# A change to a kernel

A Trainium2 kernel in raw Bass. Each change is traced through the code before it is run; then its result is given, and at the end why.

## The inputs

The reference program's inputs, by name, type and shape:

~~~text
L0_attn_x: float32 [4, 1024, 128]
L0_attn_Wq: float32 [128, 128]
L0_attn_bq: float32 [128]
L0_attn_Wk: float32 [128, 128]
L0_attn_bk: float32 [128]
L0_attn_Wv: float32 [128, 128]
L0_attn_bv: float32 [128]
L0_attn_Wo: float32 [128, 128]
L0_attn_bo: float32 [128]
L0_attn_rel_key: float32 [256, 8]
L0_ffn_w1_w: float32 [512, 128]
L0_ffn_w1_s: float32 [512]
L0_ffn_w2_w: float32 [512, 128]
L0_ffn_w2_s: float32 [512]
L0_ffn_h1_w: float32 [512, 512]
L0_ffn_h1_s: float32 [512]
L0_ffn_h2_w: float32 [512, 512]
L0_ffn_h2_s: float32 [512]
L0_ffn_w3_w: float32 [128, 512]
L0_ffn_w3_s: float32 [128]
~~~

## The kernel

This version passes the check below. Parts that the changes do not touch are left out, as marked.

~~~python
import concourse.bass as bass
from concourse import mybir
from contextlib import ExitStack
F32 = mybir.dt.float32
F32R = mybir.dt.float32r
BF16 = mybir.dt.bfloat16
ALU = mybir.AluOpType
ACT = mybir.ActivationFunctionType
AX = mybir.AxisListType
B, S, E = 4, 1024, 128
HD, H = 8, 16
P = 256
HID = 512
TOK = B * S
BLK = 128
NB = S // BLK
HG = 4
UNITS = B * H // HG
PARTS = 3
ROWS = PARTS * PARTS * HD
KROWS = 96
EPS = 1e-5
SCALE = float(HD) ** -0.5
# ... lines 24 to 29 stand in the diff
    [(2, 2, 2, 0), (3, 3, 2, 2)],
    [(6, 6, 1, 0), (7, 7, 1, 1), (2, 6, 1, 2), (3, 7, 1, 3)],
    [(4, 4, 2, 0), (5, 5, 2, 2)],
    [(0, 5, 2, 0), (0, 3, 1, 2), (4, 7, 1, 3)],
# ... lines 34 to 42 left out
MOVED = {1: 0, 2: 2, 4: 4, NG - 1: 0}
FAR = [2 * i for i in range(8)]
NEAR = [2 * i + 3 for i in range(8)]
EVENW, ODDW = 16, 7
EVENB = 8 * EVENW + 2
TCOLS = 4 * BLK
SLOTS = 3
SCOLS = 2 * TCOLS
PBUFS = 4
UH = 2 * HG
NU = B * H // UH
HPS = HG // 2
# ... lines 55 to 57 left out
QB = UH * NB
RCH = SCOLS // QB
FILL = BLK // RCH
MCH = 2
MASKS = FILL // MCH
BG = H // HG
DROW = B * H * S
FC = 512
NC = S // FC
NT = FC // 128
NZ = 4
# ... lines 69 to 77 stand in the diff
    return isinstance(u, int) and u == 0
def ap(handle, offset, dims):
    return bass.AP(handle, offset, dims)
def wait_alone(eng, sem, value, passed):
    eng.wait_ge(sem, value)
    eng.sem_inc(passed, 1)
# ... lines 84 to 87 left out
def statistics(nc, dve, st, mv, rs, src, chain, at, alone):
# ... lines 89 to 91 left out
    wait_alone(dve, chain, at, alone)
# ... lines 93 to 95 left out
    dve.wait_ge(chain, at + 1)
    nc.vector.tensor_scalar(rs[:, :], mv[:, :, 1], EPS, None, ALU.add).then_inc(chain, 1)
def normalised(nc, dve, ffn, n, which, src):
    at = n * PRE + 6 + 5 * which
    dve.wait_ge(ffn.r_sd, n * 2 + which + 1)
    nc.vector.reciprocal(ffn.rs[:, :], ffn.rs[:, :]).then_inc(ffn.r_dv, 1)
    dve.wait_ge(ffn.r_dv, at)
    for t in range(NB):
        last = nc.vector.tensor_scalar(ffn.y[:, t, :], src[:, t, :], ffn.mv[:, t, 0:1], ffn.rs[:, t:t + 1],
                                       ALU.subtract, ALU.mult)
    last.then_inc(ffn.r_dv, 1)
def attention_ffn(nc, x, Wq, bq, Wk, bk, Wv, bv, Wo, bo, rel, w1, s1, w2, s2, h1, sh1, h2, sh2, w3, s3, out):
    with ExitStack() as ctx:
        ctx.enter_context(nc.allow_non_contiguous_dma(reason="small parameters"))
        build(nc, ctx, x, Wq, bq, Wk, bk, Wv, bv, Wo, bo, rel, w1, s1, w2, s2, h1, sh1, h2, sh2, w3, s3, out)
def build(nc, ctx, x, Wq, bq, Wk, bk, Wv, bv, Wo, bo, rel, w1, s1, w2, s2, h1, sh1, h2, sh2, w3, s3, out):
    def sb(name, shape, dt=F32, where=ctx):
        return where.enter_context(nc.sbuf_tensor(name, shape, dt))
    def ps(name, shape, where=ctx):
        return where.enter_context(nc.psum_tensor(name, shape, F32))
    def sem(name):
        return ctx.enter_context(nc.semaphore(name))
    q_dram = nc.dram_tensor("q_dram", [PARTS, HD, B * H, S], BF16, kind="Internal")
    qr_dram = nc.dram_tensor("qr_dram", [PARTS, HD, B * H, S], BF16, kind="Internal")
    k_dram = nc.dram_tensor("k_dram", [HD, PARTS, B * H, S], BF16, kind="Internal")
# ... lines 121 to 124 left out
    ident = sb("ident", [128, 128])
# ... lines 126 to 129 left out
    s1_c, s2_c, sh1_c, sh2_c = (sb(n, [128, HC]) for n in ("s1_c", "s2_c", "sh1_c", "sh2_c"))
    s3_c = sb("s3_c", [128, 1])
    WEIGHTS = [("w1", w1, HC, E), ("w2", w2, HC, E), ("h1", h1, HC, HID), ("h2", h2, HC, HID), ("w3", w3, 1, HID)]
    a_small = sem("a_small")
    a_wl = [sem(f"a_wl{n}") for n in range(len(WEIGHTS))]
    def load_weight(n):
        nc.sync.dma_start(ffn.nat[n][:, :, :], WEIGHTS[n][1].rearrange("(r p) c -> p r c", p=128)).then_inc(a_wl[n], 16)
    flags = sb("flags", [1, 2], mybir.dt.int32)
    operands = ExitStack()
    q_sb = [sb(f"q_sb{p}", [KROWS, HG * S], BF16, operands) for p in range(2)]
    ffn = First()
    ffn.loaded = a_wl
    rows = ExitStack()
    ffn.y = sb("y", [128, NB, 128], F32, rows)
    ffn.oT = sb("oT", [128, S], F32, rows)
    ffn.x1T_hi = sb("x1T_hi", [128, S], F32R, rows)
    ffn.x1_first = sb("x1_first", [128, NB, 128], F32, rows)
    rows.close()
    sb("y_room", [128, NB, 128], F32, rows)
    ffn.x1T_lo = sb("x1T_lo", [128, S], F32R, rows)
    rows.close()
    q_rows = sb("q_rows", [ROWS, UH * S], BF16, operands)
    k_sb = [sb(f"k_sb{p}", [KROWS, HG * S], BF16, operands) for p in range(2)]
    v_sb = [sb(f"v_sb{p}", [128, NB, HG * 32], F32, operands) for p in range(2)]
    even = ExitStack()
    even_b = sb("even_b", [128, EVENB * BLK], F32, even)
    even.close()
    one = ExitStack()
    wq_sb, wk_sb, wv_sb = (sb(n, [128, 128], F32, one) for n in ("wq_sb", "wk_sb", "wv_sb"))
    rel_n = sb("rel_n", [128, P // 128, HD], F32, one)
    pads = sb("pads", [128, 2, 512], BF16, one)
    rel_s = sb("rel_s", [HD, P], F32, one)
    rel_r = sb("rel_r", [HD, P], F32, one)
    rel_p = sb("rel_p", [HD, PARTS, P], BF16, one)
    x_all = sb("x_all", [128, TOK], F32, one)
    xh = sb("xh", [128, NB, 128], F32, one)
    stats = sb("stats", [128, NB, 6], F32, one)
# ... lines 167 to 180 stand in the diff
    hmask = sb("hmask", [128, 2 * GAP], F32, one)
    hneg = sb("hneg", [128, 2 * GAP], F32, one)
    k_ext = sb("k_ext", [128, 2], F32, one)
    k_sel = sb("k_sel", [128, 2, 2 * GAP], F32, one)
    gap_max = sb("gap_max", [128, B], F32, one)
    gap_one = sb("gap_one", [128, 1], F32, one)
# ... lines 187 to 192 stand in the diff
    q_turned = sb("q_turned", [128, PARTS, S], BF16, one)
# ... lines 194 to 200 stand in the diff
    s_gtr = sem("s_gtr")
    s_gs = sem("s_gs")
    s_gst = sem("s_gst")
    s_gld = sem("s_gld")
# ... lines 205 to 221 left out
    s_rst = sem("s_rst")
# ... lines 223 to 229 left out
    s_vst = sem("s_vst")
    s_every = sem("s_every")
    s_wabs, s_wany = sem("s_wabs"), sem("s_wany")
    s_qst, s_kst, s_mst = sem("s_qst"), sem("s_kst"), sem("s_mst")
# ... lines 234 to 242 left out
    sp = nc.sync
    def load_rows(u, half):
        width = S // 2
        for copy in range(PARTS):
            to = ap(q_rows, copy * (UH * S) + half * width, [[PARTS * UH * S, PARTS * HD], [S, UH], [1, width]])
            sp.dma_start(to, ap(qr_dram, u * (UH * S) + half * width,
                                [[DROW, PARTS * HD], [S, UH], [1, width]])).then_inc(t_qr[half], 16)
    def load_q(u, hg):
# ... lines 251 to 256 stand in the diff
        own = PARTS * HD
        for copy in range(PARTS):
            sp.dma_start(k_sb[hg][copy * own:(copy + 1) * own, :],
                         ap(k_dram, (u * 2 + hg) * (HG * S), [[DROW, own], [1, HG * S]])).then_inc(t_k[hg], 16)
    def turned_view(to, part):
        return to[:, part, :].rearrange("p (r i) -> p r i", i=NB)
    def untouched_view(got, part):
        return got[:, part, :].rearrange("p (i r) -> p r i", i=NB)
    def sync_one(sp):
        def tokens(b):
            sp.dma_start(x_all[:, b * S:(b + 1) * S].rearrange("p (t e) -> p t e", e=E),
                         ap(x.tensor, b * (S * E), [[E, 128], [128 * E, NB], [1, E]])).then_inc(s_xin, 16)
        tokens(0)
        sp.dma_start(rel_n[:, :, :], ap(rel.tensor, 0, [[HD, 128], [128 * HD, P // 128], [1, HD]])).then_inc(s_relt, 16)
        for dst, src in ((wq_sb[:, :], Wq), (wk_sb[:, :], Wk), (wv_sb[:, :], Wv)):
# ... lines 272 to 282 stand in the diff
        sp.wait_ge(s_gst, 32)
        sp.dma_start(g_ext[:, :], ap(gx_dram, 0, [[0, H], [3, HD], [1, 3]])).then_inc(s_gld, 16)
        sp.wait_ge(s_pool, 3)
        sp.dma_start(rel_w[0:ROWS, 0:P], ap(g_dram, 0, [[0, PARTS], [P, HD * PARTS], [1, P]])).then_inc(s_rw, 16)
        sp.dma_start(rel_w[0:ROWS, P:P + BLK],
                     ap(g_dram, 0, [[0, PARTS], [P, HD * PARTS], [1, BLK]])).then_inc(s_rw, 16)
# ... lines 289 to 292 left out
        for p in range(2):
            for rows, dst, which in ((ROWS + MPARTS, q_sb[p], 0), (ROWS, k_sb[p], 1)):
                n = KROWS - rows
                sp.dma_start(ap(dst, rows * (HG * S), [[HG * S, n], [512, HG * S // 512], [1, 512]]),
# ... lines 297 to 307 stand in the diff
        def store(b, to, rows, part, got, done):
            sp.dma_start(ap(to, rows[0] * part + b * (H * S), [[S, H], [rows[1], HD], [1, S]]),
                         got[:, part, :]).then_inc(done, 16)
        def turned(b, part):
            sp.wait_ge(s_turned, b * PARTS + part + 1)
            store(b, qr_dram, (HD * DROW, DROW), part, q_turned, s_rst)
# ... lines 314 to 325 stand in the diff
                store(b, k_dram, (DROW, PARTS * DROW), part, k_parts, s_kst)
                if not last:
                    turned(b, part)
        batches(batch)
        shift(B - 1)
        for part in range(PARTS):
            turned(B - 1, part)
        sp.wait_ge(s_qst, 16 * PARTS * B)
        sp.wait_ge(s_rst, 16 * PARTS * B)
        sp.wait_ge(s_kst, 16 * PARTS * B)
        sp.wait_ge(s_mst, 16 * B)
        sp.wait_ge(s_gap, B + 3)
    def gpsimd_one(pool):
# ... lines 339 to 341 left out
        step(nc.gpsimd.memset(ident[:, :], 0.0), 1)
        step(nc.gpsimd.affine_select(out=ident[:, :], in_=ident[:, :], compare_op=ALU.not_equal, fill=1.0,
                                     base=0, pattern=[[-1, 128]], channel_multiplier=1), 2)
        step(nc.gpsimd.memset(rel_w[64:KROWS, :], 0.0), 3)
        step(nc.gpsimd.memset(hmask[:, :], 1.0), 4)
        step(nc.gpsimd.affine_select(out=hmask[:, :], in_=hmask[:, :], compare_op=ALU.is_ge, fill=0.0,
                                     base=0, pattern=[[0, 2], [-HD, GAP]], channel_multiplier=1), 5)
        step(nc.gpsimd.affine_select(out=hmask[:, :], in_=hmask[:, :], compare_op=ALU.is_ge, fill=0.0,
                                     base=HD - 1, pattern=[[0, 2], [HD, GAP]], channel_multiplier=-1), 6)
        step(nc.gpsimd.memset(hneg[:, :], 0.0), 7)
        step(nc.gpsimd.memset(gap_one[:, :], 0.0), 8)
        nc.gpsimd.memset(pads[:, 0, :], 0.0)
        step(nc.gpsimd.memset(pads[:, 1, :], 1.0), 9)
        for p in range(2):
# ... lines 356 to 361 stand in the diff
                if b > 0 and part == 0:
                    pool.wait_ge(s_rst, 16 * PARTS * b)
                nc.gpsimd.tensor_copy(turned_view(q_turned, part), untouched_view(q_parts, part)).then_inc(s_turned, 1)
            if b == 1:
# ... lines 366 to 372 stand in the diff
        def layernorm(b, first, meanwhile=None):
            tile = lambda t: x_all[:, b * S + t * E:b * S + (t + 1) * E] if isinstance(b, int) \
                else x_all[:, bass.ds(b * S + t * E, E)]
            dve.wait_ge(s_xin, b * 16 + 16)
# ... lines 377 to 384 left out
            nc.vector.tensor_scalar(var_e[:, :], mv[:, :, 1], EPS, None, ALU.add).then_inc(s_ln, 1)
# ... lines 386 to 390 left out
            nc.vector.scalar_tensor_tensor(out=nmr[:, :], in0=mv[:, :, 0], scalar=-1.0, in1=rstd[:, :],
                                           op0=ALU.mult, op1=ALU.mult).then_inc(s_ln, 1)
            dve.wait_ge(s_ln, b * LNS + 5)
            if not first:
                dve.wait_ge(s_tr, b * 2)
            for t in range(NB):
                last = nc.vector.tensor_scalar(xh[:, t, :], tile(t), rstd[:, t:t + 1], nmr[:, t:t + 1],
                                               ALU.mult, ALU.add)
            last.then_inc(s_xh, 1)
        def gap(b):
            dve.wait_ge(s_u, b * 2 + 2)
            nc.vector.tensor_reduce(out=gap_max[GAP:GAP + H, bass.ds(b, 1)], in_=p_tr[GAP:GAP + H, :], op=ALU.max,
                                    axis=AX.X).then_inc(s_gap, 1)
        def shift_rest(b):
            dve.wait_ge(s_mneg, b * 2 + 2)
# ... lines 406 to 416 stand in the diff
        def low_k(b):
            dve.wait_ge(s_mid, b * 2 + 2)
            nc.vector.tensor_tensor(k_parts[:, 2, :], k_rest[:, :], k_parts[:, 1, :], ALU.subtract).then_inc(s_low, 1)
        def batch(b, first, last_batch):
            if not last_batch:
                layernorm(b + 1, False, None if first else lambda: gap(b - 1))
            else:
                gap(b - 1)
            if not first:
# ... lines 426 to 430 left out
            if first:
                dve.wait_ge(s_gld, 16)
            nc.vector.tensor_tensor(k_ext[:, :], k_ext[:, :], g_ext[:, 0:2], ALU.add).then_inc(s_kx, 1)
# ... lines 434 to 436 left out
            if not first:
                dve.wait_ge(s_u, b * 2)
            for e in range(2):
                last = nc.vector.tensor_scalar(k_sel[:, e, :], hmask[:, :], k_ext[:, e:e + 1], None, ALU.mult)
            last.then_inc(s_sel, 1)
            dve.wait_ge(s_qf, b + 1)
            nc.vector.scalar_tensor_tensor(out=own[:, :], in0=kf[:, :], scalar=g_ext[:, 2:3], in1=qf[:, :],
                                           op0=ALU.add, op1=ALU.mult).then_inc(s_own, 1)
# ... lines 445 to 455 left out
        rel_t = p_v[0:HD, 0:P]
# ... lines 457 to 464 left out
        dve.wait_ge(s_gs, 5)
        nc.vector.tensor_tensor(rel_r[:, :], rel_s[:, :], rel_p[:, 0, :], ALU.subtract).then_inc(s_gs, 1)
        dve.wait_ge(s_gs, 6)
        nc.vector.tensor_copy(rel_p[:, 1, :], rel_r[:, :]).then_inc(s_gs, 1)
# ... lines 469 to 475 stand in the diff
        batches(batch)
        dve.wait_ge(s_wabs, CHECKS)
        nc.vector.tensor_scalar(low_max[:, :], low_max[:, :], 0.0, None, ALU.is_gt).then_inc(s_wany, 1)
        gap(B - 1)
# ... lines 480 to 482 left out
        nc.vector.tensor_reduce(out=gap_one[GAP:GAP + H, :], in_=gap_max[GAP:GAP + H, :], op=ALU.max,
# ... lines 484 to 486 left out
        shift_rest(B - 1)
        low_q(B - 1)
        dve.wait_ge(s_gsum, 1)
# ... lines 490 to 495 stand in the diff
                dve.wait_ge(s_low, B * 2 - 1)
            nc.vector.tensor_copy(turned_view(q_turned, part), untouched_view(q_parts, part)).then_inc(s_turned, 1)
        dve.wait_ge(s_gap, B + 3)
        dve.wait_ge(s_low, B * 2)
    def scalar_one(act):
# ... lines 501 to 503 left out
        def transposed(b, first):
            if not first:
# ... lines 506 to 508 left out
                nc.scalar.activation(xT[:, j * 512:(j + 1) * 512], p_tr[:, j * 512:(j + 1) * 512],
                                     ACT.Identity).then_inc(s_xT, 1)
        def low_bits(i):
# ... lines 512 to 519 stand in the diff
        def batch(b, first, last_batch):
            if not first and not last_batch:
                root(b + 1)
            act.wait_ge(s_q, b + 1)
            if not first:
                act.wait_ge(s_rest, b * 2)
                act.wait_ge(s_u, b * 2)
            nc.scalar.activation(qf[:, :], p_q[:, :], ACT.Identity, bias=bq_c[:, 0:1]).then_inc(s_qf, 1)
            act.wait_ge(s_k, b + 1)
# ... lines 529 to 534 stand in the diff
            nc.scalar.activation(q_pos[:, :], qf[:, :], ACT.Relu).then_inc(s_pos, 1)
            if last_batch:
                for c in range(FIRST_BEFORE):
                    copy_act(act, "even", c)
            if not first:
                act.wait_ge(s_turned, b * PARTS)
                act.wait_ge(s_qst, b * (16 * PARTS))
                act.wait_ge(s_kst, b * (16 * PARTS))
            nc.scalar.activation(q_parts[:, 0, :], qf[:, :], ACT.Identity).then_inc(s_hi, 1)
            act.wait_ge(s_kf, b + 1)
            nc.scalar.activation(k_parts[:, 0, :], kf[:, :], ACT.Identity).then_inc(s_hi, 1)
            act.wait_ge(s_rest, b * 2 + 1)
# ... lines 547 to 567 stand in the diff
        act.wait_ge(s_vst, B)
    def tensor_one(pe):
        pe.wait_ge(s_pool, 2)
        def transposes(b, first):
# ... lines 572 to 574 left out
            elif not first:
# ... lines 576 to 578 left out
            for t in range(NB):
                last = nc.tensor.transpose(p_tr[:, t * 128:(t + 1) * 128], xh[:, t, :], ident[:, :])
                if t % 4 == 3:
                    last.then_inc(s_tr, 1)
        def project_qk(b, first):
            pe.wait_ge(s_xT, b * 2 + 2)
            for bank, w, done, left in ((p_q, wq_sb, s_q, s_qf), (p_k, wk_sb, s_k, s_kf)):
                if not first:
# ... lines 587 to 590 left out
                last.then_inc(done, 1)
        def project_v(b, first):
            if not first:
                pe.wait_ge(s_vst, b)
# ... lines 595 to 598 left out
        def bound(b):
# ... lines 600 to 602 left out
            for j in range(2):
                c = slice(j * 512, (j + 1) * 512)
# ... lines 605 to 607 left out
        def batch(b, first, last_batch):
# ... lines 609 to 638 left out
        nc.tensor.matmul(p_tr[0:1, 128:256], low_any[:, :], ident[:, :], start=True, stop=True).then_inc(s_gsum, 1)
# ... lines 640 to 642 left out
        pe.wait_ge(s_vst, B)
    pone.close()
    one.close()
    t_cd = sem("t_cd")
    t_ca = sem("t_ca")
    sync_far, gpsimd_far, tensor_far, vector_far = \
        largest_scores(nc, sem, ident, rel_w, flags, q_sb, q_dram, k_dram, m_dram, r_dram, [(t_ca, FILL)])
    two = ExitStack()
    even = ExitStack()
# ... lines 652 to 667 left out
    t_alone = sem("t_alone")
# ... lines 669 to 672 left out
    t_rel = sem("t_rel")
    t_far = sem("t_far")
    t_near = sem("t_near")
# ... lines 676 to 700 left out
    PARTS_OF = {3: [(0, 0, 1), (1, 0, 1)], 4: [(2, 0, 2)], 5: [(2, 2, 2)]}
# ... lines 702 to 711 left out
        hg, k = divmod(k, per)
# ... lines 713 to 717 left out
    def set_of(m):
        g, hg, _ = step(m * HPS)
        return g, hg
    def entries(u):
        got = []
        for k in range(STEPS):
            got.append(("scores", u * STEPS + k))
            if k in ODD_AT:
                got.append(("odd", u * FILL + ODD_AT[k]))
            if k in EVEN_AT and u < NU - 1:
                got.append(("even", (u + 1) * FILL + EVEN_AT[k]))
            if ffn_at(u, k) is not None:
                got.append(("ffn", ffn_at(u, k)))
        if u == NU - 1:
            got += [("ffn", FFN_AT[k]) for k in range(STEPS, LATEST + 1) if k in FFN_AT]
        return got
    SLOT_OF, BEFORE = {}, {}
    opening = [("even", c) for c in range(FILL)]
    for at, entry in enumerate(opening):
        SLOT_OF[entry] = 1 + at % 2
        BEFORE[entry] = opening[at - 2] if at >= 2 else None
    order = [e for u in range(NU) for e in entries(u)]
    for at, entry in enumerate(order):
        SLOT_OF[entry] = at % SLOTS
# ... lines 742 to 748 stand in the diff
    for at, (kind, c) in enumerate(fills):
        CA[kind, c] = sum(by_act(*e) for e in fills[:at + 1])
        CD[kind, c] = at + 1 - CA[kind, c]
    REL = {e: at + 1 for at, e in enumerate(fills)}
    def freed(eng, entry):
        before = BEFORE[entry]
# ... lines 755 to 770 left out
        else:
            eng.wait_ge(t_cd, CD[before])
    def room_free(eng, m):
        if m >= 2:
            eng.wait_ge(s_turned, PARTS * B)
            eng.wait_ge(s_qst, 16 * PARTS * B)
            eng.wait_ge(s_kst, 16 * PARTS * B)
        if m == 3:
            eng.wait_ge(s_mst, 16 * B)
    def filled(eng, entry):
        eng.wait_ge(t_cd, CD[entry])
        eng.wait_ge(t_ca, CA[entry])
    def fill_views(kind, c, slot):
        r = (c % FILL) * RCH
        got = p_s[slot][:, :].rearrange("p (r h i) -> p h i r", h=UH, i=NB)
        if kind == "odd":
            to = odd_b[:, :].rearrange("p (h i r) -> p h i r", h=UH, i=ODDW)
            return to[:, :, :, r:r + RCH], got[:, :, 1:, :]
        got = p_s[slot][:, :].rearrange("p (r q) -> p q r", q=QB)
        return ap(even_b, NEAR[0] * BLK + r, [[EVENB * BLK, 128], [2 * BLK, QB], [1, RCH]]), got
    def masks(pool, u, m):
        r = m * MCH * RCH
        filled(pool, ("even", u * FILL + (m + 1) * MCH - 1))
        blocks = [[EVENB * BLK, 128], [2 * BLK, QB], [1, MCH * RCH]]
        far, near = (ap(even_b, kind[0] * BLK + r, blocks) for kind in (FAR, NEAR))
        nc.gpsimd.affine_select(out=far, in_=near, compare_op=ALU.is_ge, fill=0.0, base=-1 - r,
                                pattern=[[0, QB], [-1, MCH * RCH]],
                                channel_multiplier=1).then_inc(t_far, 1)
        wait_alone(pool, t_far, u * MASKS + m + 1, t_alone)
        nc.gpsimd.affine_select(out=near, in_=near, compare_op=ALU.is_ge, fill=MASKED, base=r,
                                pattern=[[0, QB], [1, MCH * RCH]],
                                channel_multiplier=-1).then_inc(t_near, 1)
    def widen(pool, u, hg):
        if u > 0:
            pool.wait_ge(t_pv, u * SETS - (1 - hg) * (NG - EVEN))
        at = (u * 2 + hg) * (NB * 32)
        nc.gpsimd.tensor_copy(v_sb[hg][:, :, :].rearrange("p n (h d) -> p n h d", h=HG)[:, :, :, 0:HD],
                              vo_all[:, at:at + NB * 32].rearrange("p (n h d) -> p n h d", n=NB, h=HG)).then_inc(t_v, 1)
    def relative(pe, kind, c):
        entry = (kind, c)
        u = c // FILL
        if kind == "even" and c % (FILL // 2) == 0:
            half = (c % FILL) // (FILL // 2)
            if u == 0 or half == 0:
                pe.wait_ge(t_qr[0], 16 + u * (PARTS * 16))
            else:
                pe.wait_ge(t_qr[1], u * (PARTS * 16))
        freed(pe, entry)
        slot = p_s[SLOT_OF[entry]]
        q = q_rows[:, :].rearrange("k (h r i) -> k r h i", h=UH, i=NB)
        for x in range(RCH):
            r = (c % FILL) * RCH + x
            w0 = BLK - 1 - r if kind == "odd" else P - 1 - r
            last = nc.tensor.matmul(slot[:, x * QB:(x + 1) * QB], rel_w[0:ROWS, w0:w0 + BLK], q[:, r, :, :],
                                    start=True, stop=True)
        last.then_inc(t_rel, 1)
    def copy_act(act, kind, c):
        entry = (kind, c)
        u = c // FILL
# ... lines 830 to 833 left out
        act.wait_ge(t_rel, REL[entry])
        to, got = fill_views(kind, c, SLOT_OF[entry])
        nc.scalar.activation(to, got, ACT.Copy).then_inc(t_ca, 1)
    def sync_two(sp):
        for dst, src in [(wo_sb[:, :], Wo), (bo_b[:, :], ap(bo.tensor, 0, [[0, 128], [1, 128]])),
                         (s3_c[:, :], s3.rearrange("(p a) -> p a", a=1))] + \
                [(d[:, :], ap(v.tensor, 0, [[1, 128], [128, HC]]))
                 for d, v in ((s1_c, s1), (s2_c, s2), (sh1_c, sh1), (sh2_c, sh2))]:
            sp.dma_start(dst, src).then_inc(a_small, 16)
        for u in range(1, NU):
            for half in range(2):
                sp.wait_ge(t_rel, REL["odd", (u - 1) * FILL + (half + 1) * (FILL // 2) - 1])
                load_rows(u, half)
            for hg in range(2):
# ... lines 848 to 853 stand in the diff
        for w in range(4):
            load_weight(w)
        sp.wait_ge(ffn.w, 1)
        load_weight(4)
    def gpsimd_two(pool):
        for u in range(1, NU):
            for m in range(MASKS):
# ... lines 861 to 863 left out
        pool.wait_ge(t_rel, REL["odd", NU * FILL - 1])
        pool.wait_ge(t_o, B)
        nc.gpsimd.tensor_copy(ffn.y[:, :, :].rearrange("p n (g d) -> p n g d", g=BG),
                              vo_all[:, 0:NB * 128].rearrange("p (g n d) -> p n g d", g=BG, n=NB)).then_inc(ffn.r_oc, 1)
        pool.wait_ge(ffn.r_dv, 7)
        pool.wait_ge(ffn.r_x, 16)
        nc.gpsimd.tensor_tensor(ffn.x1_first[:, :, :], ffn.x1_first[:, :, :], ffn.y[:, :, :], ALU.add).then_inc(ffn.r_x1, 1)
    def tensor_two(pe):
        def scores(u, k):
            g, hg, hp = step(k)
            entry = ("scores", u * STEPS + k)
            if k in (0, EVEN * HPS):
                pe.wait_ge(t_k[hg], (u + 1) * (PARTS * 16))
                pe.wait_ge(t_q[hg], (u + 1) * 32)
            freed(pe, entry)
            slot = p_s[SLOT_OF[entry]]
            for x in range(2):
                h = hp * 2 + x
                for j, i, n, col in PIECES[g]:
                    c = x * TCOLS + col * BLK
                    at = h * S + i * BLK
                    last = nc.tensor.matmul(slot[:, c:c + n * BLK],
                                            k_sb[hg][:, h * S + j * BLK:h * S + (j + 1) * BLK],
                                            ap(q_sb[hg], at, [[HG * S, KROWS], [2 * BLK, n], [1, BLK]]),
                                            start=True, stop=True)
            last.then_inc(t_s, 1)
        def values(u, m):
# ... lines 891 to 905 left out
            for j, i, blocks, col in PIECES[g]:
                at = (i % 2) * TCOLS + (i // 2) * BLK
# ... lines 908 to 914 left out
        def outputs(u, hg):
            pe.wait_ge(t_acc, u * 2 + hg + 1)
            for n in range(NB):
                at = (n % 2) * TCOLS + (n // 2) * BLK
# ... lines 919 to 925 left out
        def prepare(i):
# ... lines 927 to 941 left out
            elif i == HIDDEN:
                pe.wait_ge(ffn.r_dv, PRE)
                for t in range(NB):
                    last = nc.tensor.transpose(slot[:, t * 128:(t + 1) * 128], ffn.y[:, t, :], ident[:, :])
                last.then_inc(ffn.r_xtr, NC)
            else:
                c = 0
                for w, k0, nk in PARTS_OF[i]:
                    pe.wait_ge(a_wl[w], 16)
                    for k in range(k0, k0 + nk):
                        for r in range(WEIGHTS[w][2]):
                            last = nc.tensor.transpose(slot[:, c:c + 128], ffn.nat[w][:, r, k * 128:(k + 1) * 128],
                                                       ident[:, :])
                            c += 128
                last.then_inc(ffn.w, 1)
        for u in range(NU):
            for k in range(STEPS):
                scores(u, k)
                if k in ODD_AT:
                    relative(pe, "odd", u * FILL + ODD_AT[k])
                if k in EVEN_AT and u < NU - 1:
                    relative(pe, "even", (u + 1) * FILL + EVEN_AT[k])
# ... lines 964 to 972 left out
    def vector_two(dve):
        def even_term(h, pos, dims):
            return ap(even_b, (h * EVENW + pos) * BLK, [[EVENB * BLK, 128], [EVENW * BLK, 2]] + dims)
# ... lines 976 to 979 left out
        def add(u, k):
            g, hg, hp = step(k)
            h = hg * HG + hp * 2
            n = u * STEPS + k
            slot = SLOT_OF["scores", n]
            if not BIASED[g]:
                return
            if k == HPS:
                dve.wait_ge(t_near, (u + 1) * MASKS)
            if k == ESTEPS + 2 * HPS:
                filled(dve, ("odd", u * FILL + FILL - 1))
            dve.wait_ge(t_s, n + 1)
            if g in MOVED:
                m = n // HPS
                if hp == 0 and m < PBUFS:
                    room_free(dve, m)
# ... lines 996 to 999 left out
                last = nc.vector.tensor_tensor(probs[m % PBUFS][:, hp * 2:hp * 2 + 2, :], columns(slot, 0, run), term,
                                               ALU.add)
            elif g < EVEN:
                run = [[2 * BLK, 2], [1, BLK]]
                cols = columns(slot, 0, [[BLK, 2], [1, BLK]])
                last = nc.vector.tensor_tensor(cols, cols, even_term(h, NEAR[6], run), ALU.add)
            else:
                run = [[1, 3 * BLK]]
                cols = columns(slot, 0, run)
                last = nc.vector.tensor_tensor(cols, cols, odd_term(h, 4, run), ALU.add)
            last.then_inc(t_add, 1)
        def copy_fill(kind, c):
            entry = (kind, c)
            u = c // FILL
# ... lines 1014 to 1017 left out
            dve.wait_ge(t_rel, REL[entry])
            to, got = fill_views(kind, c, SLOT_OF[entry])
            nc.vector.tensor_copy(to, got).then_inc(t_cd, 1)
        def sum_up(u, hg):
            dve.wait_ge(t_pv, u * SETS + (2 * EVEN + (hg + 1) * (NG - EVEN)))
            nc.vector.tensor_tensor(o_acc[:, hg, BLK:S], o_acc[:, hg, BLK:S], p_o[:, BLK:S],
                                    ALU.add).then_inc(t_acc, 1)
        def normalise(u, hg):
            done = u * 2 + hg + 1
            dve.wait_ge(t_otr, done)
            o_t = p_o[:, :].rearrange("p (q d) -> p q d", d=32)
            nc.vector.reciprocal(o_rcp[:, :], o_t[:, :, HD]).then_inc(t_rcp, 1)
            dve.wait_ge(t_rcp, done)
            dst = vo_all[:, (done - 1) * (HG * NB * HD):done * (HG * NB * HD)]
            nc.vector.tensor_tensor(dst.rearrange("p (q d) -> p q d", d=HD), o_t[:, :, 0:HD],
                                    o_rcp[:, :].unsqueeze(2).broadcast_to([128, HG * NB, HD]),
                                    ALU.mult).then_inc(t_o, 1)
# ... lines 1035 to 1039 left out
        def split(i):
# ... lines 1041 to 1046 left out
            c, at = 0, made(i) - len(PARTS_OF[i])
            for w, k0, nk in PARTS_OF[i]:
                n = nk * WEIGHTS[w][2] * 128
                at += 1
                dve.wait_ge(ffn.hi, at)
# ... lines 1052 to 1055 left out
        def first_y():
            dve.wait_ge(ffn.r_y, NC)
            slot = p_s[SLOT_OF["ffn", PROJECT]]
            nc.vector.tensor_tensor(ffn.y[:, :, :], slot[:, :].rearrange("p (t e) -> p t e", e=E),
                                    bo_b[:, :].unsqueeze(1).broadcast_to([128, NB, 128]), ALU.add).then_inc(ffn.r_dv, NC)
# ... lines 1061 to 1069 left out
        def first(k):
# ... lines 1071 to 1089 left out
    def scalar_two(act):
        def exps(u, k):
# ... lines 1092 to 1102 left out
            got = to if step(k)[0] in MOVED else p_s[SLOT_OF["scores", n]][:, :]
            nc.scalar.activation(to, got, ACT.Exp, scale=SCALE).then_inc(t_exp, 1)
        def keep(u, hg):
            if u == 0 and hg == 0:
                act.wait_ge(s_rst, 16 * PARTS * B)
# ... lines 1108 to 1150 left out
    sync_three, gpsimd_three, tensor_three, scalar_three, vector_three = \
        stage3(nc, sb, ps, sem, ident, vo_all, x, out, WEIGHTS, ffn, flags, wo_sb, bo_b, s1_c, s2_c, sh1_c, sh2_c, s3_c)
    with nc.Block() as block:
        @block.sync
        def _(sp):
# ... lines 1156 to 1160 left out
        def _(pool):
# ... lines 1162 to 1166 left out
        def _(pe):
# ... lines 1168 to 1172 left out
        def _(dve):
# ... lines 1174 to 1178 left out
        def _(act):
# ... lines 1180 to 1182 left out
def largest_scores(nc, sem, ident, rel_w, flags, q_sb, q_dram, k_dram, m_dram, r_dram, chunks_copied):
    W = 4 * BLK
    got = ExitStack()
    got.enter_context(nc.sbuf_tensor("chunks_room", [128, EVENB * BLK], F32))
# ... lines 1187 to 1211 left out
    def sync_far(sp):
        def head(g, first):
            if not first:
                sp.wait_ge(e_part, g * EPARTS)
            sp.dma_start(q_h[:, :], ap(q_dram, g * S, [[DROW, PARTS * HD], [0, PARTS], [1, S]])).then_inc(e_load, 16)
            sp.dma_start(k_h[:, :], ap(k_dram, g * S, [[0, PARTS], [DROW, PARTS * HD], [1, S]])).then_inc(e_load, 16)
# ... lines 1218 to 1223 left out
        with sp.If(taken(sp)):
# ... lines 1225 to 1227 left out
            for hg in range(2):
                sp.dma_start(q_sb[hg][ROWS:ROWS + MPARTS, :],
                             ap(m_dram, hg * (HG * S), [[DROW, MPARTS], [1, HG * S]])).then_inc(e_back, 16)
            sp.wait_ge(e_back, 32)
    def gpsimd_far(pool):
        def head(g, first):
            wait_alone(pool, e_skew, g * 32 + 32, e_alone)
            nc.gpsimd.affine_select(out=skewed[:, :, :], in_=skewed[:, :, :], compare_op=ALU.is_ge, fill=MASKED,
                                    base=2 * BLK, pattern=[[0, NB], [-1, 3 * BLK]], channel_multiplier=1).then_inc(e_mask, 1)
        with pool.If(taken(pool)):
            turns(pool, HEADS, head)
    def tensor_far(pe):
        def head(g, first):
# ... lines 1241 to 1257 left out
            nc.tensor.transpose(p_w[0][0:NB, 0, 0:BLK], neg_max[:, :], ident[:, :]).then_inc(e_tr, 1)
# ... lines 1259 to 1263 left out
    def vector_far(dve):
        def head(g, first):
# ... lines 1266 to 1272 left out
            for i in range(NB):
                step = g * (2 * NB) + i * 2
                tile = p_w[i % 4][:, :, :].rearrange("p t w -> p (t w)")
                near = min(3, i + 1)
                end = (i + 1) * BLK
                dve.wait_ge(e_score, g * NB + i + 1)
                nc.vector.tensor_tensor(tile[:, end - near * BLK:end], tile[:, end - near * BLK:end],
                                        skewed[:, i, (3 - near) * BLK:3 * BLK], ALU.add).then_inc(e_max, 1)
# ... lines 1281 to 1299 left out
def stage3(nc, sb, ps, sem, ident, vo_all, x, out, WEIGHTS, ffn, flags, wo_sb, bo_b, s1_c, s2_c, sh1_c, sh2_c, s3_c):
# ... lines 1301 to 1332 left out
    def layers(n):
        got = [(n, 1, 0), (n, 1, 1), (n, 2, 0), (n, 2, 1)]
# ... lines 1335 to 1340 left out
    Z = {t: i + 1 for i, t in enumerate(TILES)}
    SILU, GATE = (0, 0), (0, 1)
    HID = ((1, False), (2, False))
# ... lines 1344 to 1351 left out
    def bank_free(eng, tile):
        at = Z[tile] - 1 - NZ
        if at < 0:
            return
        before = TILES[at]
        if before in GHI:
            eng.wait_ge(f_ghi, GHI[before])
        elif before in OUTS:
            eng.wait_ge(w_zT, OUTS[before])
        elif before in GATED:
# ... lines 1362 to 1374 left out
    def later(g):
        w, k = LATER[g]
        cols = slice(k, k + 1) if w == 3 else slice(0, HC)
        return ([whi, wlo][x][w][:, cols, :].rearrange("p k c -> p (k c)") for x in range(2))
    def sync_three(sp):
        def tokens(n):
            sp.dma_start(x1_rows(n), ap(x.tensor, n * (S * E), [[E, 128], [128 * E, NB], [1, E]])).then_inc(r_x, 16)
# ... lines 1382 to 1394 left out
    def gpsimd_three(pool):
        def gather(n):
            pool.wait_ge(r_otr, n * NC)
            nc.gpsimd.tensor_copy(o_cur[:, :, :].rearrange("p n (g d) -> p n g d", g=BG), heads_of(n)).then_inc(ffn.r_oc, 1)
        def add_x(n):
            pool.wait_ge(r_dv, n * PRE + 7)
            pool.wait_ge(r_x, n * 16 + 16)
            nc.gpsimd.tensor_tensor(x1_rows(n), x1_rows(n), y[:, :, :], ALU.add).then_inc(r_x1, 1)
        def add_x1(n):
            pool.wait_ge(w_dv, n * POST + POST)
            nc.gpsimd.tensor_tensor(res[n % 2][:, :, :], res[n % 2][:, :, :], x1_rows(n), ALU.add).then_inc(w_sum, 1)
        def split(n, k):
            for o in range(HC):
                at = gate(n, k, o)
                pool.wait_ge(f_mul, at)
# ... lines 1410 to 1412 left out
                pool.wait_ge(f_hi, at)
# ... lines 1414 to 1428 left out
    def tensor_three(pe):
# ... lines 1430 to 1433 left out
        def weight(g):
# ... lines 1435 to 1438 left out
            for t in range(NT):
                got = ffn.nat[w][:, t, k * 128:(k + 1) * 128] if w == 3 else ffn.nat[w][:, 0, t * 128:(t + 1) * 128]
# ... lines 1441 to 1467 left out
        def layer(n, l, k, low_parts):
# ... lines 1469 to 1471 left out
            else:
                if l == 1:
                    pe.wait_ge(f_lo0, gate(n, k, HC - 1))
                else:
                    pe.wait_ge(f_lo, hid(n, l - 1, k, HC - 1))
                hi, lo = ([t[k][(l + 1) % 2][:, j, :] for j in range(HC)] for t in (hid_hi, hid_lo))
            for tile in layer_tiles(n, l, k):
# ... lines 1479 to 1481 left out
                cols = slice(o * 128, (o + 1) * 128)
# ... lines 1483 to 1533 left out
    def scalar_three(act):
# ... lines 1535 to 1546 left out
        def pre_hi(n):
            if n > 0:
                act.wait_ge(f_z, Z[n - 1, 0, 1, 1, HC - 1])
# ... lines 1550 to 1552 left out
        def weight_hi(g):
            act.wait_ge(ffn.w, EARLY + g + 1)
            hi, _ = later(g)
            nc.scalar.activation(hi, p_post[g % NC][:, :], ACT.Copy).then_inc(ffn.hi, 1)
        def silus(n, k):
            for tile in layer_tiles(n, 0, k):
# ... lines 1559 to 1564 left out
                nc.scalar.activation(act_f[k][:, o, :], bank(tile)[:, :], ACT.Silu,
                                     scale=s1_c[:, o:o + 1]).then_inc(f_act, 1)
                if n == 0 and o % 2 == 1:
                    weight_hi(2 * k + o // 2)
        def gelus(n, l, k):
            for tile in layer_tiles(n, l, k):
# ... lines 1571 to 1577 left out
                nc.scalar.activation(act_f[k][:, o, :], bank(tile)[:, :], ACT.Gelu, scale=sc).then_inc(f_act, 1)
                nc.scalar.activation(hid_hi[k][l % 2][:, o, :], bank(tile)[:, :], ACT.Gelu, scale=sc).then_inc(f_ghi, 1)
        def outputs(n, k):
# ... lines 1581 to 1584 left out
            nc.scalar.activation(zT[:, k * FC:(k + 1) * FC], bank(tile)[:, :], ACT.Copy,
                                 scale=s3_c[:, 0:1]).then_inc(w_zT, 1)
# ... lines 1587 to 1612 left out
    def vector_three(dve):
        def pre_y(n):
            if n > 0:
                dve.wait_ge(r_xtr, n * NC)
            for k in range(NC):
                dve.wait_ge(r_y, n * NC + k + 1)
                nc.vector.tensor_tensor(y[:, k * NT:(k + 1) * NT, :], p_pre[k][:, :].rearrange("p (t e) -> p t e", e=E),
                                        bo_b[:, :].unsqueeze(1).broadcast_to([128, NT, 128]), ALU.add).then_inc(r_dv, 1)
# ... lines 1621 to 1653 left out
        def gated(n, k):
            for o in range(HC):
# ... lines 1656 to 1658 left out
                nc.vector.scalar_tensor_tensor(out=act_f[k][:, o, :], in0=bank(tile)[:, :],
                                               scalar=s2_c[:, o:o + 1], in1=act_f[k][:, o, :],
                                               op0=ALU.mult, op1=ALU.mult).then_inc(f_mul, 1)
# ... lines 1662 to 1696 left out
        nc.vector.tensor_tensor(res[(B - 1) % 2][:, :, :], res[(B - 1) % 2][:, :, :], x1_rows(B - 1), ALU.add).then_inc(w_last, 1)
# ... lines 1698 to 1716 left out
~~~

## The check

Each version is built for the chip and then run in the instruction-level simulator with its race detector on. The run must end, and the outputs must be finite and agree with the reference within bounds. A version can fail by a data race, a semaphore race, a deadlock, NaN or inf, wrong values, a read of memory that it has not written, or a refusal by the build. The simulator fills memory that was never written with NaN and refuses most reads of bytes that still belong to an earlier tile.

## Change 1, to the kernel above

~~~diff
--- before.py
+++ after.py
@@ -24,6 +24,7 @@
 LIMIT = 60.0 / SCALE
 GAP = 32
 MASKED = -1.0e30
+UNCAPPED = 3.0e38
 PIECES = [
     [(0, 4, 2, 0), (1, 5, 2, 2)],
     [(0, 0, 2, 0), (1, 1, 2, 2)],
@@ -69,9 +70,10 @@
 HC = HID // 128
 PRE, POST = 12, 5
 MPARTS = 2
-EVEN_REST = 912
-STORED_ROOM = 4360
+EVEN_REST = 144
+STORED_ROOM = 5184
 FIRST_BEFORE = 4
+FIRST_ACT = 6
 class First:
     pass
 def is_first(u):
@@ -167,14 +169,15 @@
     mv = sb("mv", [128, NB, 2], F32, one)
     var_e, std, rstd, nmr = (sb(n, [128, NB], F32, one) for n in ("var_e", "std", "rstd", "nmr"))
     xT = sb("xT", [128, S], F32, one)
-    CHECKS = 3
+    CHECKS = 2
+    CHECKED = (HC * E * 2 + HC * HID * 2 + HID) // CHECKS
     every = sb("every", [128, HC * E * 2 + HC * HID * 2 + HID], F32, one)
-    low_part = sb("low_part", [128, HC * HID], F32, one)
+    low_part = sb("low_part", [128, CHECKED], F32, one)
     sb("even_rest", [128, EVEN_REST], F32, one)
     qf, kf, q_rest, k_rest = (sb(n, [128, S], F32, one) for n in ("qf", "kf", "q_rest", "k_rest"))
     q_pos = sb("q_pos", [128, S], F32, one)
     own = sb("own", [128, S], F32, one)
-    bv_b = sb("bv_b", [128, NB, 128], F32, one)
+    bv_b = sb("bv_b", [128, 128], F32, one)
     bq_c, bk_c, r0_c, kb_c = (sb(n, [128, 1], F32, one) for n in ("bq_c", "bk_c", "r0_c", "kb_c"))
     gx = sb("gx", [HD, 3], F32, one)
     g_ext = sb("g_ext", [128, 3], F32, one)
@@ -187,6 +190,8 @@
     gap_any = sb("gap_any", [128, 1], F32, one)
     low_max = sb("low_max", [128, CHECKS], F32, one)
     low_any = sb("low_any", [128, 1], F32, one)
+    exp_warm = sb("exp_warm", [128, 1], F32, one)
+    far_keep, near_cap = (sb(n, [128, MCH * RCH], F32, one) for n in ("far_keep", "near_cap"))
     sb("stored_room", [128, STORED_ROOM], F32, one)
     q_parts, k_parts = (sb(n, [128, PARTS, S], BF16, one) for n in ("q_parts", "k_parts"))
     m_parts = sb("m_parts", [H, MPARTS, S], BF16, one)
@@ -194,7 +199,8 @@
     pone = ExitStack()
     p_tr, p_q, p_k, p_v = (ps(n, [128, S], pone) for n in ("p_tr", "p_q", "p_k", "p_v"))
     s_alone = sem("s_alone")
-    s_par = sem("s_par")
+    s_par, s_bv = sem("s_par"), sem("s_bv")
+    s_last = sem("s_last")
     s_wts = sem("s_wts")
     s_relt = sem("s_relt")
     s_pads = sem("s_pads")
@@ -251,6 +257,8 @@
         at = (u * 2 + hg) * (HG * S)
         sp.dma_start(q_sb[hg][0:ROWS, :], ap(q_dram, at,
                      [[DROW, PARTS * HD], [0, PARTS], [1, HG * S]])).then_inc(t_q[hg], 16)
+    def load_m(u, hg):
+        at = (u * 2 + hg) * (HG * S)
         sp.dma_start(q_sb[hg][ROWS:ROWS + MPARTS, :], ap(m_dram, at,
                      [[DROW, MPARTS], [1, HG * S]])).then_inc(t_q[hg], 16)
     def load_k(u, hg):
@@ -272,11 +280,11 @@
             sp.dma_start(dst, src).then_inc(s_wts, 16)
         for dst, src in ((bq_c[:, :], bq.rearrange("(p a) -> p a", a=1)),
                          (bk_c[:, :], bk.rearrange("(p a) -> p a", a=1)),
-                         (r0_c[:, :], ap(rel.tensor, 0, [[0, H], [1, HD], [1, 1]])),
-                         (bv_b[:, :, :], ap(bv.tensor, 0, [[0, 128], [0, NB], [1, 128]]))):
+                         (r0_c[:, :], ap(rel.tensor, 0, [[0, H], [1, HD], [1, 1]]))):
             sp.dma_start(dst, src).then_inc(s_par, 16)
         sp.wait_ge(s_xin, 16)
         tokens(1)
+        sp.dma_start(bv_b[:, :], ap(bv.tensor, 0, [[0, 128], [1, 128]])).then_inc(s_bv, 16)
         sp.wait_ge(s_gs, 9)
         sp.dma_start(g_dram.ap(), rel_p[:, :, :]).then_inc(s_gst, 16)
         sp.dma_start(gx_dram.ap(), gx[:, :]).then_inc(s_gst, 16)
@@ -297,11 +305,6 @@
                              ap(pads, which * 512, [[2 * 512, n], [0, HG * S // 512], [1, 512]])).then_inc(s_pads, 16)
         sp.wait_ge(s_pads, 16 * 4)
         sp.wait_ge(s_rw, 32)
-        c = 0
-        for _, w, rows, cols in WEIGHTS:
-            sp.dma_start(every[:, c:c + rows * cols].rearrange("p (r c) -> p r c", r=rows),
-                         w.rearrange("(r p) c -> p r c", p=128)).then_inc(s_every, 16)
-            c += rows * cols
         def shift(b):
             sp.wait_ge(s_mr, b + 1)
             sp.dma_start(ap(m_dram, b * (H * S), [[S, H], [DROW, MPARTS], [1, S]]), m_parts[:, :, :]).then_inc(s_mst, 16)
@@ -314,12 +317,22 @@
         def batch(b, first, last):
             if b == 2:
                 sp.wait_ge(s_mst, 16)
+                for hg in range(2):
+                    load_m(0, hg)
+            if not first:
+                shift(b - 1)
+            if b == 1:
+                for done in (s_qst, s_kst, s_rst):
+                    sp.wait_ge(done, 16 * PARTS)
                 sp.dma_start(q_rows[:, :], ap(qr_dram, 0, [[DROW, PARTS * HD], [0, PARTS], [1, UH * S]])).then_inc(t_qr[0], 16)
                 for hg in range(2):
                     load_k(0, hg)
                     load_q(0, hg)
-            if not first:
-                shift(b - 1)
+                c = 0
+                for _, w, rows, cols in WEIGHTS:
+                    sp.dma_start(every[:, c:c + rows * cols].rearrange("p (r c) -> p r c", r=rows),
+                                 w.rearrange("(r p) c -> p r c", p=128)).then_inc(s_every, 16)
+                    c += rows * cols
             for part, made in enumerate((s_hi, s_mid, s_low)):
                 sp.wait_ge(made, b * 2 + 2)
                 store(b, q_dram, (HD * DROW, DROW), part, q_parts, s_qst)
@@ -356,6 +369,14 @@
             pad = v_sb[p][:, :, :].rearrange("p n (h d) -> p n h d", h=HG)
             step(nc.gpsimd.memset(pad[:, :, :, HD:32], 0.0), 10 + 2 * p)
             step(nc.gpsimd.memset(pad[:, :, :, HD:HD + 1], 1.0), 11 + 2 * p)
+        r = FIRST_ACT * RCH
+        nc.gpsimd.memset(far_keep[:, :], 1.0).then_inc(s_last, 1)
+        nc.gpsimd.memset(near_cap[:, :], UNCAPPED).then_inc(s_last, 1)
+        pool.wait_ge(s_last, 2)
+        nc.gpsimd.affine_select(out=far_keep[:, :], in_=far_keep[:, :], compare_op=ALU.is_ge, fill=0.0, base=-1 - r,
+                                pattern=[[-1, MCH * RCH]], channel_multiplier=1).then_inc(s_last, 1)
+        nc.gpsimd.affine_select(out=near_cap[:, :], in_=near_cap[:, :], compare_op=ALU.is_ge, fill=MASKED, base=r,
+                                pattern=[[1, MCH * RCH]], channel_multiplier=-1).then_inc(s_last, 1)
         for b in range(B - 1):
             for part, made in enumerate((s_hi, s_mid, s_low)):
                 pool.wait_ge(made, b * 2 + 1)
@@ -366,7 +387,7 @@
                 pool.wait_ge(s_vst, 1)
                 for hg in range(2):
                     widen(pool, 0, hg)
-        for m in range(MASKS):
+        for m in range(FIRST_ACT // MCH):
             masks(pool, 0, m)
         pool.wait_ge(s_gap, B + 3)
     def vector_one(dve):
@@ -406,11 +427,14 @@
             nc.vector.scalar_tensor_tensor(out=m_parts[:, 1, :], in0=p_tr[0:H, :], scalar=-1.0, in1=m_parts[:, 0, :],
                                            op0=ALU.mult, op1=ALU.subtract).then_inc(s_mr, 1)
         def biased_v(b):
+            if b == 0:
+                dve.wait_ge(s_bv, 16)
             dve.wait_ge(s_v, b + 1)
             to = vo_all[:, b * (NB * 128):(b + 1) * (NB * 128)]
             nc.vector.tensor_tensor(to.rearrange("p (g n x) -> p g n x", g=BG, n=NB),
                                     p_v[:, :].rearrange("p (n g x) -> p g n x", n=NB, g=BG),
-                                    bv_b[:, :, :].rearrange("p n (g x) -> p g n x", g=BG), ALU.add).then_inc(s_vst, 1)
+                                    bv_b[:, :].rearrange("p (g x) -> p g x", g=BG).unsqueeze(2).broadcast_to([128, BG, NB, 128 // BG]),
+                                    ALU.add).then_inc(s_vst, 1)
         def low_q(b):
             dve.wait_ge(s_mid, b * 2 + 1)
             nc.vector.tensor_tensor(q_parts[:, 2, :], q_rest[:, :], q_parts[:, 1, :], ALU.subtract).then_inc(s_low, 1)
@@ -469,7 +493,7 @@
         dve.wait_ge(s_gs, 7)
         nc.vector.tensor_tensor(rel_p[:, 2, :], rel_r[:, :], rel_p[:, 1, :], ALU.subtract).then_inc(s_gs, 1)
         nc.vector.tensor_copy(gx[:, 2:3], rel_s[:, P - 1:P]).then_inc(s_gs, 1)
-        dve.wait_ge(s_par, 4 * 16)
+        dve.wait_ge(s_par, 3 * 16)
         nc.vector.tensor_tensor(kb_c[:, :], bk_c[:, :], r0_c[:, :], ALU.add).then_inc(s_gs, 1)
         dve.wait_ge(s_pool, 8)
         nc.vector.tensor_scalar(hneg[:, GAP:GAP + H], hmask[:, GAP:GAP + H], -1.0, None, ALU.mult).then_inc(s_gs, 1)
@@ -490,6 +514,16 @@
         nc.vector.tensor_reduce(out=flags[:, :], in_=p_tr[0:1, 0:256].rearrange("p (f c) -> p f c", f=2), op=ALU.max,
                                 axis=AX.X).then_inc(s_gap, 1)
         low_k(B - 1)
+        dve.wait_ge(s_last, 4)
+        for c in range(FIRST_ACT, FILL):
+            dve.wait_ge(t_rel, REL["even", c])
+            near, got = fill_views("even", c, SLOT_OF["even", c])
+            far = ap(even_b, FAR[0] * BLK + c * RCH, [[EVENB * BLK, 128], [2 * BLK, QB], [1, RCH]])
+            kept = slice((c - FIRST_ACT) * RCH, (c - FIRST_ACT + 1) * RCH)
+            keep, cap = (t[:, kept].unsqueeze(1).broadcast_to([128, QB, RCH]) for t in (far_keep, near_cap))
+            nc.vector.tensor_tensor(far, got, keep, ALU.mult).then_inc((t_far, t_near)[c - FIRST_ACT], 1)
+            nc.vector.tensor_tensor(near, got, cap, ALU.min).then_inc(t_cd, 1)
+        dve.wait_ge(t_cd, FILL - FIRST_ACT)
         dve.wait_ge(s_rst, 16 * PARTS * (B - 1))
         for part in range(PARTS):
             if part == 2:
@@ -512,8 +546,7 @@
             act.wait_ge(s_every, 16 * len(WEIGHTS))
             if i > 0:
                 act.wait_ge(s_wabs, i)
-            n = every.shape[1]
-            c = slice(i * (HC * HID), min((i + 1) * (HC * HID), n))
+            c = slice(i * CHECKED, (i + 1) * CHECKED)
             low = every[:, c].bitcast(mybir.dt.uint16).rearrange("p (c two) -> p c two", two=2)[:, :, 0]
             nc.scalar.activation(low_part[:, 0:c.stop - c.start], low, ACT.Copy,
                                  accum_out=low_max[:, i:i + 1]).then_inc(s_wabs, 1)
@@ -529,6 +562,8 @@
             nc.scalar.activation(kf[:, :], p_k[:, :], ACT.Identity, bias=kb_c[:, 0:1]).then_inc(s_kf, 1)
             if first:
                 root(1)
+            if b == 2:
+                low_bits(0)
             if not last_batch:
                 transposed(b + 1, False)
             act.wait_ge(s_qf, b + 1)
@@ -547,21 +582,21 @@
             nc.scalar.activation(q_parts[:, 1, :], q_rest[:, :], ACT.Identity).then_inc(s_mid, 1)
             act.wait_ge(s_rest, b * 2 + 2)
             nc.scalar.activation(k_parts[:, 1, :], k_rest[:, :], ACT.Identity).then_inc(s_mid, 1)
+            if b == 2:
+                low_bits(1)
             if not first:
                 act.wait_ge(s_mst, b * 16)
             for j in range(2):
                 act.wait_ge(s_u, b * 2 + j + 1)
                 nc.scalar.activation(m_parts[:, 0, j * 512:(j + 1) * 512], p_tr[0:H, j * 512:(j + 1) * 512],
                                      ACT.Identity, scale=-1.0).then_inc(s_mneg, 1)
-            if first:
-                for i in range(CHECKS):
-                    low_bits(i)
             if last_batch:
-                for c in range(FIRST_BEFORE, FILL):
+                for c in range(FIRST_BEFORE, FIRST_ACT):
                     copy_act(act, "even", c)
+                nc.scalar.activation(exp_warm[:, :], ident[:, 0:1], ACT.Exp, scale=0.0)
         root(0)
         transposed(0, True)
-        act.wait_ge(s_par, 4 * 16)
+        act.wait_ge(s_par, 3 * 16)
         act.wait_ge(s_gs, 10)
         batches(batch)
         act.wait_ge(s_low, B * 2)
@@ -742,7 +777,7 @@
         BEFORE[entry] = order[at - SLOTS] if at >= SLOTS else (None, opening[-2], opening[-1])[at]
     def by_act(kind, c):
         if (kind, c) in opening:
-            return True
+            return c < FIRST_ACT
         return c % FILL in (ACT_ODD if kind == "odd" else ACT_EVEN).values()
     fills = opening + [e for e in order if e[0] in ("odd", "even")]
     CD, CA = {}, {}
@@ -848,6 +883,7 @@
                 sp.wait_ge(t_s, u * STEPS - (1 - hg) * (NG - EVEN) * HPS)
                 load_k(u, hg)
                 load_q(u, hg)
+                load_m(u, hg)
         sp.wait_ge(t_rel, REL["odd", NU * FILL - 1])
         sp.dma_start(ffn.x1_first[:, :, :], ap(x.tensor, 0, [[E, 128], [128 * E, NB], [1, E]])).then_inc(ffn.r_x, 16)
         sp.wait_ge(t_add, added((NU - 1) * STEPS + ESTEPS))
~~~

### Trace

1. Hunks in order.
   - `UNCAPPED` is added; `EVEN_REST` 912→144, `STORED_ROOM` 4360→5184, `FIRST_ACT = 6`.
   - `CHECKS` 3→2; `low_part` shrinks to `CHECKED`; `bv_b` becomes [128,128].
   - New tiles `exp_warm`, `far_keep`, `near_cap`; new semaphores `s_bv`, `s_last`.
   - `load_m` is split from `load_q`; the bias load moves to `s_bv`; `s_par` waits drop to 48.
   - The `every` loads and the unit-0 loads move to sync batch 1, and `load_m(0, hg)` to batch 2.
   - Pool builds the two masks and runs `masks` for `FIRST_ACT // MCH` trips only.
   - `biased_v` broadcasts the bias.
   - Vector fills even 6 and 7, incrementing `t_far`, `t_near` and `t_cd`.
   - `low_bits` moves to batch 2; ACT copies only up to `FIRST_ACT`, then warms Exp; `by_act` follows; `sync_two` adds `load_m`.

2. Space. `even_b` is 130*128*4 = 66560 bytes. The tiles of `one` up to `xT` take 32192, and `every` takes 5632*4 = 22528, reaching 54720. The new `low_part` is 2816*4 = 11264, reaching 65984, and `even_rest` adds 576: 66560 exactly. The old sum, 54720+8192+3648, is also 66560. Beyond it, `bv_b` frees 3584 bytes, and the masks take 2*128. With tiles rounded up to 32 bytes `exp_warm` takes 32, and the net is -3296, which is the growth of `stored_room` (824*4). The layout after it is held in place.

3. Loads. At sync b=1, does `load_q(0, hg)` read DRAM that is still being stored? Unit 0 is heads 0 to 7, all in batch 0. `for done in (s_qst, s_kst, s_rst): sp.wait_ge(done, 16 * PARTS)` waits for 48 on each, and only batch 0's three stores per semaphore have been issued by then. The DMA notes in the Trainium skill say that the full increment means the data has landed, so this closes. `load_m(0, hg)` at b=2 follows `sp.wait_ge(s_mst, 16)`, when only `shift(0)` has been issued. `t_q[hg]` reaches 16+16 = 32 for unit 0, and `scores` waits `(u + 1) * 32`; later units issue both loads too.

4. `every`. Its five loads are issued at sync b=1, and ACT waits `16 * len(WEIGHTS)` = 80 at b=2. Can sync stall before them on ACT's batch 2? `shift(0)` needs `s_mr` 1, made from batch 0's parts, and the stores waited for are batch 0's. No cycle is printed. `low_bits(0)` covers columns 0 to 2816 and `low_bits(1)` 2816 to 5632. Vector passes `s_wabs` 2 before its own writes over those bytes.

5. Bias. `s_par` now has three loads, 48, matching both printed waits. `bv_b` arrives by `s_bv`, waited at b=0. The view [128,4,1,32] broadcast to [128,4,8,32] matches the output `p (g n x)` with g=4, n=8, x=32, so the values are the same.

6. Masks. Both memsets raise `s_last` to 2, pool waits for 2, and the two selects raise it to 4. With r = 96, `far_keep` is 1 where p-1-96-i >= 0, and `near_cap` keeps 3e38 where 96+i-p >= 0, else -1e30. Product and minimum give the far and near values that `masks(pool, 0, 3)` gave. 3e38 is finite in fp32. Vector waits `s_last` 4 before reading.

7. Vector's fill. `far` and `near` are [128,64,16] in SBUF, `got` is [128,64,16] in PSUM, and the mask is a broadcast SBUF tile: one PSUM input, which the PSUM page allows. Is the slot freed too early? `near` increments `t_cd` after `far` on the same FIFO engine. CD for even 6 is 1 and for even 7 is 2, CA is 6 for both, so the opening's freeing counts agree. Old contents of `one`: PE's `t_rel` comes after its projections in order, so the weights and `xT` are dead.

8. Semaphore totals. `masks` raises `t_far` and `t_near` by one each for m = 0, 1, 2. Vector raises one more by `.then_inc((t_far, t_near)[c - FIRST_ACT], 1)`: c=6 gives `t_far`, c=7 gives `t_near`. Totals are 4 and 4, so Vector's wait `t_near >= (u + 1) * MASKS` = 4 at u=0 needs all four. Unit 1's `masks` starts at 4+0+1 = 5, also consistent.

9. Are the intermediate waits consistent too? `masks` contains `wait_alone(pool, t_far, u * MASKS + m + 1, t_alone)`. At u=0 pool waits for 1, 2 and 3 in turn, each meant to be its own far select just issued. Vector's c=6 increment now goes to the same semaphore. Is it ordered after pool's third far select? Before it Vector waits `s_last` 4, which pool gives before the batches, and `t_rel` REL even 6 = 7.

10. PE reaches fill 6 through `freed`, whose predecessor is even 4 (`opening[at - 2]`), copied by ACT. ACT's copies wait on `t_rel`. Some lines of `copy_act` and `freed` are left out, but the opening chain shown is PE and ACT only. Vector's earlier waits (`s_gap`, `s_gsum`, `s_wabs`) are fed by Vector, PE and ACT work of the batches; pool waits on `s_gap` only after its masks. The `s_turned` increments that pool gives precede its masks. Nothing printed makes Vector follow pool's masks.

11. A schedule by hand: ACT copies evens 0 to 5, PE completes fills 6 and 7, and Vector finishes far for c=6, taking `t_far` up by one while pool is still at m=0. Pool's wait for 1 is then met by Vector's increment rather than by the far select for m=0. The same substitution fits 2 at m=1 and 3 at m=2. The near select then overwrites in place the `near` columns that the far select reads. The GPSIMD page states that consecutive Pool instructions are no barrier between the Q7 cores; here each core keeps its own partitions, but the wait the kernel relies on is no longer specific to its producer.

12. Does the end of Vector's run save it? The wait `t_cd >= FILL - FIRST_ACT` follows both fills and concerns only Vector's increments. Pool's `filled` for m<3 uses CD = 0, so it does not hold Vector off or follow it. The increments on `t_far` remain unordered between two engines.

13. Weighing. Space, loads, bias, mask arithmetic and totals close. The open point is `t_far`, shared by Vector and Pool during unit 0, where Pool's waits for 1 to 3 can be met by either engine's increment. Any ordering would have to sit in an unprinted line, and the diff adds none. The likely forecast is a semaphore race report, with a data race on `near` only its consequence.

Verdict before the run: it fails with a semaphore race (chance of passing: 17 in 100).

### Result

The version failed with a semaphore race.

~~~text
SemaphoreRace: DVE (I-10031) increments semaphore 180:t_far from 3 to 4 and is not ordered after Pool (I-469)'s wait for it >= 1, which can be met by Pool (I-467) (incremented it to 1) and also by this update: on hardware the wait may pass after either.
~~~

## Trying a fix

Step 11 found it: DVE's I-10031 raises `t_far` (here 3 to 4) with nothing ordering it after Pool's I-469 wait for 1, meant for I-467. Vector must follow Pool's third `t_far` wait; `t_near` at 3 proves that, protects c=7's increment too, and keeps both totals at 4.

~~~diff
--- before.py
+++ after.py
@@ -516,4 +516,5 @@
         low_k(B - 1)
         dve.wait_ge(s_last, 4)
+        dve.wait_ge(t_near, FIRST_ACT // MCH)
         for c in range(FIRST_ACT, FILL):
             dve.wait_ge(t_rel, REL["even", c])
~~~

Pool issues each near select after its `t_far` wait, so three `t_near` increments put all three waits before Vector's first increment. The new risk is a deadlock: Pool's masks need even 0 to 5 from ACT, and Vector's c=7 already needs even 5 copied before PE can refill its slot, so no cycle is printed. Totals stay 4. A hidden second fault in the moved loads or the reused space remains the larger doubt. Chance of passing: 77 in 100.

The patched version passed the check.

The pass confirms that the wait on `t_near` cures the fault for the check without a deadlock; the patched version was not run on a chip. It adds more order than needed: Vector's fills of even 6 and 7 no longer overlap Pool's first three masks. The try's "Vector must follow Pool's third `t_far` wait" is stricter than the rule: a wait by Vector for `t_far` at 3 would also do, because its increment would then follow the increments that Pool's waits count. A semaphore of Vector's own would do too, with later counts lowered. The wait for `t_far` at 3 was not run.

## Why change 1 failed

For a wait for at least a count, an increment that the wait does not count is safe when ordered after that wait, or after the increments it counted; it races only when ordered after neither, as Vector's increment was. In the passing kernel Pool ran all four masks and alone incremented `t_far`.

The early wait guards Pool's near select. Both Pool selects start at partition 0, and the GPSIMD page has each core finish its share first, so it predicts no chip damage; not run.

On a chip. Only the checker objects to this; by the code and the pages no harm to the result on a chip follows (not run).

The trace in hindsight. The forecast was right. Steps 8 to 11 decided it. Step 1 is false on one point: `low_part` does not shrink to `CHECKED` but grows, from 2048 columns to 2816; step 2 counts its bytes rightly, so nothing later rests on the slip. The recount agrees: 66560 bytes, net -3296, CD 1 and 2, totals of 4 and 4. The message settles the doubt left open in step 13 about an unprinted ordering line. Steps 10 and 13 rested partly on left-out lines of `freed` and `copy_act`. The data race on `near` named in step 13 as a consequence was not reported.

To carry over. When part of a producer's work moves to another engine, check every intermediate wait on the semaphore it kept using, not just the final total: an increment from the new engine that is ordered neither after such a wait nor after the increments it counts can meet it early.
